# First version of a raw Bass DLRM tower: indirect embedding gather, a two-layer CIN over shifted field products, and a three-layer top MLP, pipelined over five engines

A Trainium2 kernel in raw Bass, reviewed for correctness before it was run.

## The reference

~~~python
import numpy as np
import jax
import jax.numpy as jnp
def _softmax(x, axis=-1):
    return jax.nn.softmax(x, axis=axis)
def _gelu(x):
    return jax.nn.gelu(x, approximate=True)
def _silu(x):
    return jax.nn.silu(x)
def _sigmoid(x):
    return jax.nn.sigmoid(x)
def _layernorm(x, axis=-1, eps=1e-05):
    m = jnp.mean(x, axis=axis, keepdims=True)
    v = jnp.var(x, axis=axis, keepdims=True)
    return (x - m) / jnp.sqrt(v + eps)
def _scatter_add(tgt, idx, src, axis=0):
    return tgt.at[idx].add(src)
def _segment_sum(src, seg, n):
    return jax.ops.segment_sum(src, seg, n)
kernel_name = 'mk_dlrm_tower_d1_rec_r8_d69d74'
def setup_inputs(seed: int=0):
    np.random.seed(seed)
    _w = jnp.asarray
    def _rec_inputs():
        import jax
        import jax.numpy as jnp
        _tk = jax.random.key(seed)
        dense_ctx = jax.random.normal(jax.random.fold_in(_tk, 190), (1024, 16), jnp.float32)
        ids = jnp.stack([jax.random.randint(jax.random.fold_in(_tk, 200 + f), (1024,), 0, v, jnp.int32) for f, v in enumerate([12500, 1250, 125000, 1000, 1250, 12500, 12500, 1000, 1250, 12500, 1250, 1000, 1000, 125000, 12500, 1000, 1250, 12500, 1250, 12500, 1000, 125000, 1250, 1000, 12500, 1250, 1250, 1000, 1000, 1000, 1000, 1000])], axis=1)
        tbl_0 = 0.05 * jax.random.normal(jax.random.fold_in(_tk, 500 + 0), (12500, 64), jnp.float32)
        tbl_1 = 0.05 * jax.random.normal(jax.random.fold_in(_tk, 500 + 1), (1250, 64), jnp.float32)
        tbl_2 = 0.05 * jax.random.normal(jax.random.fold_in(_tk, 500 + 2), (125000, 64), jnp.float32)
        tbl_3 = 0.05 * jax.random.normal(jax.random.fold_in(_tk, 500 + 3), (1000, 64), jnp.float32)
        tbl_4 = 0.05 * jax.random.normal(jax.random.fold_in(_tk, 500 + 4), (1250, 64), jnp.float32)
        tbl_5 = 0.05 * jax.random.normal(jax.random.fold_in(_tk, 500 + 5), (12500, 64), jnp.float32)
        tbl_6 = 0.05 * jax.random.normal(jax.random.fold_in(_tk, 500 + 6), (12500, 64), jnp.float32)
        tbl_7 = 0.05 * jax.random.normal(jax.random.fold_in(_tk, 500 + 7), (1000, 64), jnp.float32)
        tbl_8 = 0.05 * jax.random.normal(jax.random.fold_in(_tk, 500 + 8), (1250, 64), jnp.float32)
        tbl_9 = 0.05 * jax.random.normal(jax.random.fold_in(_tk, 500 + 9), (12500, 64), jnp.float32)
        tbl_10 = 0.05 * jax.random.normal(jax.random.fold_in(_tk, 500 + 10), (1250, 64), jnp.float32)
        tbl_11 = 0.05 * jax.random.normal(jax.random.fold_in(_tk, 500 + 11), (1000, 64), jnp.float32)
        tbl_12 = 0.05 * jax.random.normal(jax.random.fold_in(_tk, 500 + 12), (1000, 64), jnp.float32)
        tbl_13 = 0.05 * jax.random.normal(jax.random.fold_in(_tk, 500 + 13), (125000, 64), jnp.float32)
        tbl_14 = 0.05 * jax.random.normal(jax.random.fold_in(_tk, 500 + 14), (12500, 64), jnp.float32)
        tbl_15 = 0.05 * jax.random.normal(jax.random.fold_in(_tk, 500 + 15), (1000, 64), jnp.float32)
        tbl_16 = 0.05 * jax.random.normal(jax.random.fold_in(_tk, 500 + 16), (1250, 64), jnp.float32)
        tbl_17 = 0.05 * jax.random.normal(jax.random.fold_in(_tk, 500 + 17), (12500, 64), jnp.float32)
        tbl_18 = 0.05 * jax.random.normal(jax.random.fold_in(_tk, 500 + 18), (1250, 64), jnp.float32)
        tbl_19 = 0.05 * jax.random.normal(jax.random.fold_in(_tk, 500 + 19), (12500, 64), jnp.float32)
        tbl_20 = 0.05 * jax.random.normal(jax.random.fold_in(_tk, 500 + 20), (1000, 64), jnp.float32)
        tbl_21 = 0.05 * jax.random.normal(jax.random.fold_in(_tk, 500 + 21), (125000, 64), jnp.float32)
        tbl_22 = 0.05 * jax.random.normal(jax.random.fold_in(_tk, 500 + 22), (1250, 64), jnp.float32)
        tbl_23 = 0.05 * jax.random.normal(jax.random.fold_in(_tk, 500 + 23), (1000, 64), jnp.float32)
        tbl_24 = 0.05 * jax.random.normal(jax.random.fold_in(_tk, 500 + 24), (12500, 64), jnp.float32)
        tbl_25 = 0.05 * jax.random.normal(jax.random.fold_in(_tk, 500 + 25), (1250, 64), jnp.float32)
        tbl_26 = 0.05 * jax.random.normal(jax.random.fold_in(_tk, 500 + 26), (1250, 64), jnp.float32)
        tbl_27 = 0.05 * jax.random.normal(jax.random.fold_in(_tk, 500 + 27), (1000, 64), jnp.float32)
        tbl_28 = 0.05 * jax.random.normal(jax.random.fold_in(_tk, 500 + 28), (1000, 64), jnp.float32)
        tbl_29 = 0.05 * jax.random.normal(jax.random.fold_in(_tk, 500 + 29), (1000, 64), jnp.float32)
        tbl_30 = 0.05 * jax.random.normal(jax.random.fold_in(_tk, 500 + 30), (1000, 64), jnp.float32)
        tbl_31 = 0.05 * jax.random.normal(jax.random.fold_in(_tk, 500 + 31), (1000, 64), jnp.float32)
        _rk = jax.random.fold_in(_tk, 7)
        W_top1 = 0.0693375 * jax.random.normal(jax.random.fold_in(_tk, 801), (208, 512), jnp.float32)
        W_top2 = 0.0441942 * jax.random.normal(jax.random.fold_in(_tk, 802), (512, 256), jnp.float32)
        W_top3 = 0.0625 * jax.random.normal(jax.random.fold_in(_tk, 803), (256, 1), jnp.float32)
        b_top1 = jnp.zeros((512,), jnp.float32)
        b_top2 = jnp.zeros((256,), jnp.float32)
        return (dense_ctx, ids, tbl_0, tbl_1, tbl_2, tbl_3, tbl_4, tbl_5, tbl_6, tbl_7, tbl_8, tbl_9, tbl_10, tbl_11, tbl_12, tbl_13, tbl_14, tbl_15, tbl_16, tbl_17, tbl_18, tbl_19, tbl_20, tbl_21, tbl_22, tbl_23, tbl_24, tbl_25, tbl_26, tbl_27, tbl_28, tbl_29, tbl_30, tbl_31, W_top1, b_top1, W_top2, b_top2, W_top3)
    dense_ctx, ids, tbl_0, tbl_1, tbl_2, tbl_3, tbl_4, tbl_5, tbl_6, tbl_7, tbl_8, tbl_9, tbl_10, tbl_11, tbl_12, tbl_13, tbl_14, tbl_15, tbl_16, tbl_17, tbl_18, tbl_19, tbl_20, tbl_21, tbl_22, tbl_23, tbl_24, tbl_25, tbl_26, tbl_27, tbl_28, tbl_29, tbl_30, tbl_31, W_top1, b_top1, W_top2, b_top2, W_top3 = _rec_inputs()
    def _L0_rec_setup():
        import jax, jax.numpy as jnp
        import numpy as np
        B, F_SIZE, DIM = (256, 32, 64)
        LAYER_SIZES = (128, 128)
        def _cin_forward(inputs, Ws, bs):
            batch, _, dim = inputs.shape
            x0 = inputs
            h = inputs
            finals = []
            n_layers = len(Ws)
            for i in range(n_layers):
                H = h.shape[1]
                M = x0.shape[1]
                z = jnp.einsum('bhd,bmd->bhmd', h, x0).reshape(batch, H * M, dim)
                out = jnp.einsum('bcd,oc->bod', z, Ws[i]) + bs[i][None, :, None]
                out = jax.nn.relu(out)
                size = Ws[i].shape[0]
                if i != n_layers - 1:
                    h = out[:, :size // 2, :]
                    finals.append(out[:, size // 2:, :])
                else:
                    finals.append(out)
            result = jnp.concatenate(finals, axis=1)
            return jnp.sum(result, axis=-1)
        key = jax.random.key(seed)
        k1, k2, k3 = jax.random.split(key, 3)
        inputs = jax.random.normal(k1, (B, F_SIZE, DIM), dtype=jnp.float32)
        W0 = jax.random.normal(k2, (128, F_SIZE * F_SIZE), dtype=jnp.float32) * 0.03
        b0 = jnp.zeros((128,), dtype=jnp.float32)
        W1 = jax.random.normal(k3, (128, 64 * F_SIZE), dtype=jnp.float32) * 0.03
        b1 = jnp.zeros((128,), dtype=jnp.float32)
        return {'inputs': inputs, 'W0': W0, 'b0': b0, 'W1': W1, 'b1': b1}
    _L0_rec_all = _L0_rec_setup()
    _L0_rec_in = {k: v for k, v in _L0_rec_all.items() if k in ('W0', 'b0', 'W1', 'b1')}
    del _L0_rec_all
    return {'dense_ctx': dense_ctx, 'ids': ids, 'tbl_0': tbl_0, 'tbl_1': tbl_1, 'tbl_2': tbl_2, 'tbl_3': tbl_3, 'tbl_4': tbl_4, 'tbl_5': tbl_5, 'tbl_6': tbl_6, 'tbl_7': tbl_7, 'tbl_8': tbl_8, 'tbl_9': tbl_9, 'tbl_10': tbl_10, 'tbl_11': tbl_11, 'tbl_12': tbl_12, 'tbl_13': tbl_13, 'tbl_14': tbl_14, 'tbl_15': tbl_15, 'tbl_16': tbl_16, 'tbl_17': tbl_17, 'tbl_18': tbl_18, 'tbl_19': tbl_19, 'tbl_20': tbl_20, 'tbl_21': tbl_21, 'tbl_22': tbl_22, 'tbl_23': tbl_23, 'tbl_24': tbl_24, 'tbl_25': tbl_25, 'tbl_26': tbl_26, 'tbl_27': tbl_27, 'tbl_28': tbl_28, 'tbl_29': tbl_29, 'tbl_30': tbl_30, 'tbl_31': tbl_31, 'W_top1': W_top1, 'b_top1': b_top1, 'W_top2': W_top2, 'b_top2': b_top2, 'W_top3': W_top3, 'L0_rec_W0': _L0_rec_in['W0'], 'L0_rec_b0': _L0_rec_in['b0'], 'L0_rec_W1': _L0_rec_in['W1'], 'L0_rec_b1': _L0_rec_in['b1']}
def reference(dense_ctx, ids, tbl_0, tbl_1, tbl_2, tbl_3, tbl_4, tbl_5, tbl_6, tbl_7, tbl_8, tbl_9, tbl_10, tbl_11, tbl_12, tbl_13, tbl_14, tbl_15, tbl_16, tbl_17, tbl_18, tbl_19, tbl_20, tbl_21, tbl_22, tbl_23, tbl_24, tbl_25, tbl_26, tbl_27, tbl_28, tbl_29, tbl_30, tbl_31, W_top1, b_top1, W_top2, b_top2, W_top3, L0_rec_W0, L0_rec_b0, L0_rec_W1, L0_rec_b1):
    import jax
    import jax.numpy as jnp
    def _L0_rec_ref(inputs, W0, b0, W1, b1):
        import jax, jax.numpy as jnp
        import numpy as np
        B, F_SIZE, DIM = (256, 32, 64)
        LAYER_SIZES = (128, 128)
        def _cin_forward(inputs, Ws, bs):
            batch, _, dim = inputs.shape
            x0 = inputs
            h = inputs
            finals = []
            n_layers = len(Ws)
            for i in range(n_layers):
                H = h.shape[1]
                M = x0.shape[1]
                z = jnp.einsum('bhd,bmd->bhmd', h, x0).reshape(batch, H * M, dim)
                out = jnp.einsum('bcd,oc->bod', z, Ws[i]) + bs[i][None, :, None]
                out = jax.nn.relu(out)
                size = Ws[i].shape[0]
                if i != n_layers - 1:
                    h = out[:, :size // 2, :]
                    finals.append(out[:, size // 2:, :])
                else:
                    finals.append(out)
            result = jnp.concatenate(finals, axis=1)
            return jnp.sum(result, axis=-1)
        return _cin_forward(inputs, (W0, W1), (b0, b1))
    e = jnp.stack([tbl_0[ids[:, 0]], tbl_1[ids[:, 1]], tbl_2[ids[:, 2]], tbl_3[ids[:, 3]], tbl_4[ids[:, 4]], tbl_5[ids[:, 5]], tbl_6[ids[:, 6]], tbl_7[ids[:, 7]], tbl_8[ids[:, 8]], tbl_9[ids[:, 9]], tbl_10[ids[:, 10]], tbl_11[ids[:, 11]], tbl_12[ids[:, 12]], tbl_13[ids[:, 13]], tbl_14[ids[:, 14]], tbl_15[ids[:, 15]], tbl_16[ids[:, 16]], tbl_17[ids[:, 17]], tbl_18[ids[:, 18]], tbl_19[ids[:, 19]], tbl_20[ids[:, 20]], tbl_21[ids[:, 21]], tbl_22[ids[:, 22]], tbl_23[ids[:, 23]], tbl_24[ids[:, 24]], tbl_25[ids[:, 25]], tbl_26[ids[:, 26]], tbl_27[ids[:, 27]], tbl_28[ids[:, 28]], tbl_29[ids[:, 29]], tbl_30[ids[:, 30]], tbl_31[ids[:, 31]]], axis=1)
    z = _L0_rec_ref(e, L0_rec_W0, L0_rec_b0, L0_rec_W1, L0_rec_b1)
    z = z.reshape(z.shape[0], -1)
    h = jnp.concatenate([z, dense_ctx], axis=1)
    h = jnp.maximum(h @ W_top1 + b_top1, 0.0)
    h = jnp.maximum(h @ W_top2 + b_top2, 0.0)
    y = h @ W_top3
    return y
_drawn_inputs = setup_inputs
def setup_inputs(seed=0):
    import zlib
    import numpy as np
    out = dict(_drawn_inputs(seed))
    spreads = {'b_top1': (0.0, 2.0),
     'b_top2': (0.0, 2.0),
     'L0_rec_b0': (0.0, 0.1),
     'L0_rec_b1': (0.0, 0.611)}
    factors = {'tbl_0': 8.0,
     'tbl_1': 8.0,
     'tbl_2': 8.0,
     'tbl_3': 8.0,
     'tbl_4': 8.0,
     'tbl_5': 8.0,
     'tbl_6': 8.0,
     'tbl_7': 8.0,
     'tbl_8': 8.0,
     'tbl_9': 8.0,
     'tbl_10': 8.0,
     'tbl_11': 8.0,
     'tbl_12': 8.0,
     'tbl_13': 8.0,
     'tbl_14': 8.0,
     'tbl_15': 8.0,
     'tbl_16': 8.0,
     'tbl_17': 8.0,
     'tbl_18': 8.0,
     'tbl_19': 8.0,
     'tbl_20': 8.0,
     'tbl_21': 8.0,
     'tbl_22': 8.0,
     'tbl_23': 8.0,
     'tbl_24': 8.0,
     'tbl_25': 8.0,
     'tbl_26': 8.0,
     'tbl_27': 8.0,
     'tbl_28': 8.0,
     'tbl_29': 8.0,
     'tbl_30': 8.0,
     'tbl_31': 8.0,
     'L0_rec_W0': 8.0,
     'L0_rec_W1': 7.99,
     'dense_ctx': 21.508}
    for name, (base, spread) in spreads.items():
        noise = np.random.default_rng([zlib.crc32(name.encode()), seed]).standard_normal(out[name].shape)
        drawn = base * np.exp(spread * noise) if base else spread * noise
        out[name] = jnp.asarray(drawn.astype(out[name].dtype))
    for name, factor in factors.items():
        out[name] = (out[name] * factor).astype(out[name].dtype)
    return out
~~~

## The kernel

A first version; none has passed the check yet.

The kernel gathers 32 embedding rows per sample and writes each 16-sample chunk twice to DRAM, so that cyclic field shifts become plain row windows when the chunk is loaded back. VectorE forms products of fields with shifted fields, and TensorE contracts them with permuted CIN weights. Layer 0 uses the symmetry of the pairs, so it needs only five product tiles. ScalarE applies bias and relu, replicates the hidden half for layer 1 and sums over the embedding dimension with `accum_out`. Chunks alternate parity, a ring of seven product buffers joins VectorE to TensorE, and the top MLP runs once at the end.

~~~python
import numpy as np
import concourse.bass as bass
from concourse import mybir
from contextlib import ExitStack
FIELDS, DIM, BATCH, OUTS = 32, 64, 1024, 128
HID = OUTS // 2
GROUPS = 128 // FIELDS
CHUNK = 16
COLS = CHUNK * DIM
CHUNKS = BATCH // CHUNK
PER_GROUP = CHUNK // GROUPS
SHIFTS = FIELDS // GROUPS
FULL0 = FIELDS // 2 // GROUPS
REST0 = FIELDS // 2
TILES0 = FULL0 + 1
TILES1 = 2 * SHIFTS
EARLY1 = TILES1 // 2
PER_CHUNK = TILES0 + TILES1
RING = 7
BANK = 512
BANKS = COLS // BANK
T1, T2 = 512, 256
DENSE = 16
def dlrm_tower(nc, ids, table_base, tables, dense, w0_im, w0_mi, b0, w1, b1, wt1, bt1, wt2, bt2, wt3, out):
    f32, i32 = mybir.dt.float32, mybir.dt.int32
    ALU, ACT = mybir.AluOpType, mybir.ActivationFunctionType
    ctx = ExitStack()
    with ctx:
        def sb(name, shape, dt=f32):
            return ctx.enter_context(nc.sbuf_tensor(name, shape, dt))
        def ps(name, shape):
            return ctx.enter_context(nc.psum_tensor(name, shape, f32))
        def sem(name):
            return ctx.enter_context(nc.semaphore(name))
        x_dram = nc.dram_tensor("x_twice", [CHUNKS, 2, FIELDS, COLS], f32, kind="Internal").ap()
        ids_sb = sb("ids_sb", [128, CHUNKS * PER_GROUP], i32)
        base_sb = sb("base_sb", [128, 1], i32)
        rows_sb = [sb(f"rows_sb{p}", [128, PER_GROUP], i32) for p in range(2)]
        gath = [sb(f"gath{p}", [128, PER_GROUP * DIM]) for p in range(2)]
        x4 = [sb(f"x4_{p}", [128, COLS]) for p in range(2)]
        shifts = [sb(f"shifts{p}", [128, SHIFTS, COLS]) for p in range(2)]
        h4 = [sb(f"h4_{p}", [128, 2, COLS]) for p in range(2)]
        prod = [sb(f"prod{r}", [128, COLS]) for r in range(RING)]
        relu_out = sb("relu_out", [128, DIM])
        w0_sb = sb("w0_sb", [128, TILES0, OUTS])
        w0_mi_sb = sb("w0_mi_sb", [128, TILES0, OUTS])
        w1_sb = sb("w1_sb", [128, TILES1, OUTS])
        b0_sb = sb("b0_sb", [128, 1])
        b1_sb = sb("b1_sb", [128, 1])
        sum0 = sb("sum0", [128, BATCH])
        sum1 = sb("sum1", [128, BATCH])
        dense_sb = sb("dense_sb", [DENSE, BATCH])
        wt1_s0 = sb("wt1_s0", [OUTS - HID, T1])
        wt1_s1 = sb("wt1_s1", [OUTS, T1])
        wt1_d = sb("wt1_d", [DENSE, T1])
        bt1_sb = sb("bt1_sb", [128, T1 // 128])
        wt2_sb = sb("wt2_sb", [128, T1 // 128, T2])
        bt2_sb = sb("bt2_sb", [128, T2 // 128])
        wt3_sb = sb("wt3_sb", [128, T2 // 128])
        top1 = sb("top1", [128, T1 // 128, BATCH])
        top2 = sb("top2", [128, T2 // 128, BATCH])
        y_sb = sb("y_sb", [1, BATCH])
        acc0 = ps("acc0", [128, COLS])
        acc1 = [ps(f"acc1_{p}", [128, COLS]) for p in range(2)]
        acc_top = ps("acc_top", [128, BATCH])
        ids_in = sem("ids_in")
        cin_w_in = sem("cin_w_in")
        bias_in = sem("bias_in")
        top_w_in = sem("top_w_in")
        rows_ready = sem("rows_ready")
        w0_ready = sem("w0_ready")
        gathered = [sem(f"gathered{p}") for p in range(2)]
        stored = [sem(f"stored{p}") for p in range(2)]
        front_in = [sem(f"front_in{p}") for p in range(2)]
        back_in = [sem(f"back_in{p}") for p in range(2)]
        prod_ready = sem("prod_ready")
        prod_used = sem("prod_used")
        acc0_ready = sem("acc0_ready")
        acc0_free = sem("acc0_free")
        acc1_ready = sem("acc1_ready")
        acc1_free = sem("acc1_free")
        h_ready = sem("h_ready")
        top_ready = sem("top_ready")
        top_free = sem("top_free")
        y_out = sem("y_out")
        def number(c):
            return c[0] * 2 + c[1]
        def after(c):
            return (c[0], 1) if c[1] == 0 else (c[0] + 1, 0)
        LAST = CHUNKS - 1
        def at0(c, t):
            first = isinstance(c[0], int) and number(c) == 0
            return t if first else number(c) * PER_CHUNK + (TILES0 + EARLY1 - PER_CHUNK + t)
        def at1(c, j):
            last = isinstance(c[0], int) and number(c) == LAST
            return number(c) * PER_CHUNK + (TILES0 + j + (TILES0 if j >= EARLY1 and not last else 0))
        def slot(first, c, j):
            if isinstance(c[0], int):
                return first(c, j) % RING
            return first((3, c[1]), j) % RING
        def steps(engine, step, tail):
            for n in range(2):
                step((0, n), True)
            with engine.Fori(1, CHUNKS // 2 - 1) as half:
                for parity in range(2):
                    step((half, parity), False)
            step((CHUNKS // 2 - 1, 0), False)
            tail((CHUNKS // 2 - 1, 1))
        TOP1_GROUPS = T1 // 128 * (BATCH // BANK)
        TOP2_GROUPS = T2 // 128 * (BATCH // BANK)
        TOP_GROUPS = TOP1_GROUPS + TOP2_GROUPS + BATCH // BANK
        def top_groups():
            halves = [slice(n * BANK, (n + 1) * BANK) for n in range(BATCH // BANK)]
            for m in range(T1 // 128):
                out_rows = slice(m * 128, (m + 1) * 128)
                for h in halves:
                    yield (top1[:, m, h], [(wt1_s0[:, out_rows], sum0[0:OUTS - HID, h]),
                                           (wt1_s1[:, out_rows], sum1[:, h]),
                                           (wt1_d[:, out_rows], dense_sb[:, h])], ACT.Relu, bt1_sb[:, m:m + 1], 128)
            for m in range(T2 // 128):
                out_rows = slice(m * 128, (m + 1) * 128)
                for h in halves:
                    yield (top2[:, m, h], [(wt2_sb[:, k, out_rows], top1[:, k, h]) for k in range(T1 // 128)],
                           ACT.Relu, bt2_sb[:, m:m + 1], 128)
            for h in halves:
                yield (y_sb[:, h], [(wt3_sb[:, k:k + 1], top2[:, k, h]) for k in range(T2 // 128)],
                       ACT.Copy, None, 1)
        block = ctx.enter_context(nc.Block())
        @block.gpsimd
        def _(pool):
            pool.wait_ge(ids_in, 32)
            def gather(c, first):
                p = c[1]
                if not first:
                    pool.wait_ge(stored[p], c[0] * (16 * GROUPS))
                pool.tensor_tensor(rows_sb[p][:, :], ids_sb[:, bass.ds(number(c) * PER_GROUP, PER_GROUP)],
                                   base_sb[:, 0:1].to_broadcast([128, PER_GROUP]), ALU.add).then_inc(rows_ready, 1)
                pool.wait_ge(rows_ready, number(c) + 1)
                for j in range(PER_GROUP):
                    pool.indirect_dma_start(
                        gath[p][:, j * DIM:(j + 1) * DIM], None, tables,
                        bass.IndirectOffsetOnAxis(ap=rows_sb[p][:, j:j + 1], axis=0),
                    ).then_inc(gathered[p], 16)
            steps(pool, gather, lambda c: gather(c, False))
        @block.sync
        def _(sp):
            sp.dma_start(ids_sb[:, :], ids).then_inc(ids_in, 16)
            sp.dma_start(base_sb[:, :], table_base).then_inc(ids_in, 16)
            sp.dma_start(w0_sb[:, :, :], w0_im).then_inc(cin_w_in, 16)
            sp.dma_start(w0_mi_sb[:, :, :], w0_mi).then_inc(cin_w_in, 16)
            sp.dma_start(w1_sb[:, :, :], w1).then_inc(cin_w_in, 16)
            sp.dma_start(b0_sb[:, :], b0).then_inc(bias_in, 16)
            sp.dma_start(b1_sb[:, :], b1).then_inc(bias_in, 16)
            def store(c):
                p = c[1]
                sp.wait_ge(gathered[p], c[0] * (16 * PER_GROUP) + 16 * PER_GROUP)
                w = PER_GROUP * DIM
                for g in range(GROUPS):
                    src = gath[p][g * FIELDS:(g + 1) * FIELDS, :].rearrange("f (a n) -> f a n", a=1)\
                        .to_broadcast([FIELDS, 2, w])
                    dst = x_dram[bass.ds(number(c), 1), :, :, g * w:(g + 1) * w].rearrange("a r f n -> (a f) r n")
                    sp.dma_start(dst, src).then_inc(stored[p], 16)
            def load(c, first):
                p = c[1]
                sp.wait_ge(stored[p], c[0] * (16 * GROUPS) + 16 * GROUPS)
                x = x_dram[bass.ds(number(c), 1), :, :, :].rearrange("a r f n -> (a r f) n")
                if not first:
                    sp.wait_ge(prod_ready, at1((c[0] - 1, p), 2 * TILES0 - 1) + 1)
                def group(g, lo, hi):
                    src = x[g + GROUPS * lo:g + GROUPS * lo + FIELDS, :]
                    rows = bass.AP(src.tensor, src.offset, [[COLS, FIELDS], [GROUPS * COLS, hi - lo], [1, COLS]])
                    return shifts[p][g * FIELDS:(g + 1) * FIELDS, lo:hi, :], rows
                for g in range(GROUPS):
                    sp.dma_start(x4[p][g * FIELDS:(g + 1) * FIELDS, :], x[0:FIELDS, :]).then_inc(front_in[p], 16)
                for g in range(GROUPS):
                    sp.dma_start(*group(g, 0, TILES0)).then_inc(front_in[p], 16)
                if not first:
                    sp.wait_ge(prod_ready, at1((c[0] - 1, p), TILES1 - 1) + 1)
                for g in range(GROUPS):
                    sp.dma_start(*group(g, TILES0, SHIFTS)).then_inc(back_in[p], 16)
            store((0, 0))
            def step(c, first):
                store(after(c))
                load(c, first)
            steps(sp, step, lambda c: load(c, False))
            sp.dma_start(dense_sb[:, :], dense).then_inc(top_w_in, 16)
            sp.dma_start(wt1_s0[:, :], wt1[0:OUTS - HID, :]).then_inc(top_w_in, 16)
            sp.dma_start(wt1_s1[:, :], wt1[OUTS - HID:2 * OUTS - HID, :]).then_inc(top_w_in, 16)
            sp.dma_start(wt1_d[:, :], wt1[2 * OUTS - HID:, :]).then_inc(top_w_in, 16)
            sp.dma_start(wt2_sb[:, :, :], wt2).then_inc(top_w_in, 16)
            sp.dma_start(wt3_sb[:, :], wt3).then_inc(top_w_in, 16)
            sp.dma_start(bt1_sb[:, :], bt1).then_inc(top_w_in, 16)
            sp.dma_start(bt2_sb[:, :], bt2).then_inc(top_w_in, 16)
            sp.wait_ge(top_free, TOP_GROUPS)
            sp.dma_start(out.rearrange("b a -> a b"), y_sb[:, :]).then_inc(y_out, 16)
            sp.wait_ge(y_out, 16)
        @block.vector
        def _(dve):
            dve.wait_ge(cin_w_in, 48)
            for lo, hi, t0, t1 in ((FIELDS, 2 * FIELDS, 0, 1), (2 * FIELDS, 128, 0, 1), (0, 128, 1, FULL0),
                                   (0, REST0, FULL0, TILES0)):
                part = w0_sb[lo:hi, t0:t1, :]
                dve.tensor_tensor(part, part, w0_mi_sb[lo:hi, t0:t1, :], ALU.add).then_inc(w0_ready, 1)
            def layer0(c, first):
                p = c[1]
                dve.wait_ge(front_in[p], c[0] * (16 * 2 * GROUPS) + 16 * 2 * GROUPS)
                for t in range(TILES0):
                    rows = 128 if t < FULL0 else REST0
                    if not first or at0(c, t) >= RING:
                        dve.wait_ge(prod_used, at0(c, t) - (RING - 1))
                    r = slot(at0, c, t)
                    dve.tensor_tensor(prod[r][0:rows, :], x4[p][0:rows, :], shifts[p][0:rows, t, :],
                                      ALU.mult).then_inc(prod_ready, 1)
            def layer1(c, first, lo, hi):
                p = c[1]
                for j in range(lo, hi):
                    if j == 0:
                        dve.wait_ge(h_ready, number(c) + 1)
                    if j == 2 * TILES0:
                        dve.wait_ge(back_in[p], c[0] * (16 * GROUPS) + 16 * GROUPS)
                    if not first or at1(c, j) >= RING:
                        dve.wait_ge(prod_used, at1(c, j) - (RING - 1))
                    r = slot(at1, c, j)
                    dve.tensor_tensor(prod[r][:, :], h4[p][:, j % 2, :], shifts[p][:, j // 2, :],
                                      ALU.mult).then_inc(prod_ready, 1)
            layer0((0, 0), True)
            def step(c, first):
                layer1(c, first, 0, EARLY1)
                layer0(after(c), first and c[1] == 0)
                layer1(c, first, EARLY1, TILES1)
            steps(dve, step, lambda c: layer1(c, False, 0, TILES1))
        @block.tensor
        def _(pe):
            pe.wait_ge(cin_w_in, 48)
            pe.wait_ge(w0_ready, 4)
            def layer0(c, first):
                if not first:
                    pe.wait_ge(acc0_free, number(c))
                for t in range(TILES0):
                    rows = 128 if t < FULL0 else REST0
                    pe.wait_ge(prod_ready, at0(c, t) + 1)
                    r = slot(at0, c, t)
                    for n in range(BANKS):
                        last = pe.matmul(acc0[:, n * BANK:(n + 1) * BANK], w0_sb[0:rows, t, :],
                                         prod[r][0:rows, n * BANK:(n + 1) * BANK],
                                         start=t == 0, stop=t == TILES0 - 1)
                    last.then_inc(prod_used, 1)
            def layer1(c, first, lo, hi):
                p = c[1]
                if lo == 0 and not first:
                    pe.wait_ge(acc1_free, number(c) - 1)
                for j in range(lo, hi):
                    pe.wait_ge(prod_ready, at1(c, j) + 1)
                    r = slot(at1, c, j)
                    for n in range(BANKS):
                        last = pe.matmul(acc1[p][:, n * BANK:(n + 1) * BANK], w1_sb[:, j, :],
                                         prod[r][:, n * BANK:(n + 1) * BANK],
                                         start=j == 0, stop=j == TILES1 - 1)
                    last.then_inc(prod_used, 1)
            layer0((0, 0), True)
            def step(c, first):
                layer1(c, first, 0, EARLY1)
                layer0(after(c), False)
                layer1(c, first, EARLY1, TILES1)
            steps(pe, step, lambda c: layer1(c, False, 0, TILES1))
            pe.wait_ge(top_w_in, 16 * 8)
            pe.wait_ge(acc0_free, CHUNKS)
            pe.wait_ge(acc1_free, CHUNKS)
            for n, (_, pairs, _, _, m) in enumerate(top_groups()):
                if n >= 2:
                    pe.wait_ge(top_free, n - 1)
                if n == TOP1_GROUPS or n == TOP1_GROUPS + TOP2_GROUPS:
                    pe.wait_ge(top_free, n)
                dst = acc_top[0:m, n % 2 * BANK:(n % 2 + 1) * BANK]
                for i, (w, x) in enumerate(pairs):
                    last = pe.matmul(dst, w, x, start=i == 0, stop=i == len(pairs) - 1)
                last.then_inc(top_ready, 1)
        @block.scalar
        def _(act):
            act.wait_ge(bias_in, 32)
            def sums(acc, bias, to, c, free):
                for b in range(CHUNK):
                    last = act.activation(relu_out[:, :], acc[:, b * DIM:(b + 1) * DIM], ACT.Relu,
                                          bias=bias[:, 0:1],
                                          accum_out=to[:, bass.ds(number(c) * CHUNK + b, 1)])
                last.then_inc(free, 1)
            def read0(c, first):
                p = c[1]
                act.wait_ge(prod_used, at0(c, TILES0 - 1) + 1)
                if not first:
                    act.wait_ge(prod_ready, at1((c[0] - 1, p), TILES1 - 1) + 1)
                for half in range(2):
                    lo = HID + half * FIELDS
                    for g in range(GROUPS):
                        last = act.activation(h4[p][g * FIELDS:(g + 1) * FIELDS, half, :],
                                              acc0[lo:lo + FIELDS, :], ACT.Relu, bias=b0_sb[lo:lo + FIELDS, 0:1])
                last.then_inc(h_ready, 1)
                sums(acc0, b0_sb, sum0, c, acc0_free)
            read0((0, 0), True)
            def step(c, first):
                read0(after(c), first and c[1] == 0)
                act.wait_ge(prod_used, at1(c, TILES1 - 1) + 1)
                sums(acc1[c[1]], b1_sb, sum1, c, acc1_free)
            def tail(c):
                act.wait_ge(prod_used, at1(c, TILES1 - 1) + 1)
                sums(acc1[c[1]], b1_sb, sum1, c, acc1_free)
            steps(act, step, tail)
            act.wait_ge(top_w_in, 16 * 8)
            for n, (to, _, func, bias, m) in enumerate(top_groups()):
                act.wait_ge(top_ready, n + 1)
                src = acc_top[0:m, n % 2 * BANK:(n % 2 + 1) * BANK]
                if bias is None:
                    act.activation(to, src, func).then_inc(top_free, 1)
                else:
                    act.activation(to, src, func, bias=bias).then_inc(top_free, 1)
def kernel(**inputs):
    import concourse.bacc as bacc
    from concourse.bass_utils import run_bass_kernel_spmd
    a = {k: np.asarray(v) for k, v in inputs.items()}
    names = [f"tbl_{f}" for f in range(FIELDS)]
    tables = np.concatenate([a[n] for n in names], axis=0)
    starts = np.cumsum([0] + [a[n].shape[0] for n in names[:-1]]).astype(np.int32)
    ids = a["ids"].reshape(CHUNKS, GROUPS, PER_GROUP, FIELDS).transpose(1, 3, 0, 2).reshape(128, -1)
    base = np.tile(starts, GROUPS).reshape(128, 1)
    i = np.arange(FIELDS)
    order = np.r_[HID:OUTS, 0:HID]
    w0 = a["L0_rec_W0"].reshape(OUTS, FIELDS, FIELDS)[order]
    w1 = a["L0_rec_W1"].reshape(OUTS, 2, FIELDS, FIELDS)
    def tile0(w, swap):
        t = np.empty((GROUPS, FIELDS, TILES0, OUTS), w.dtype)
        for s in range(GROUPS * TILES0):
            m = (i + s) % FIELDS
            t[s % GROUPS, :, s // GROUPS, :] = (w[:, m, i] if swap else w[:, i, m]).T
        return t.reshape(128, TILES0, OUTS)
    t1 = np.empty((GROUPS, FIELDS, SHIFTS, 2, OUTS), w1.dtype)
    for s in range(FIELDS):
        for half in range(2):
            t1[s % GROUPS, :, s // GROUPS, half, :] = w1[:, half, i, (i + s) % FIELDS].T
    arrays = {
        "ids": ids, "table_base": base, "tables": tables, "dense": a["dense_ctx"].T,
        "w0_im": tile0(w0, False), "w0_mi": tile0(w0, True), "b0": a["L0_rec_b0"][order].reshape(128, 1),
        "w1": t1.reshape(128, TILES1, OUTS), "b1": a["L0_rec_b1"].reshape(128, 1),
        "wt1": a["W_top1"], "bt1": a["b_top1"].reshape(-1, 128).T,
        "wt2": a["W_top2"].reshape(-1, 128, T2).transpose(1, 0, 2), "bt2": a["b_top2"].reshape(-1, 128).T,
        "wt3": a["W_top3"].reshape(-1, 128).T,
    }
    nc = bacc.Bacc("TRN2", target_bir_lowering=False, num_devices=1)
    arrays = {f"in_{k}": np.ascontiguousarray(v) for k, v in arrays.items()}
    args = [nc.dram_tensor(k, v.shape, mybir.dt.from_np(v.dtype), kind="ExternalInput").ap()
            for k, v in arrays.items()]
    out = nc.dram_tensor("out_y", (BATCH, 1), mybir.dt.float32, kind="ExternalOutput").ap()
    dlrm_tower(nc, *args, out)
    r = run_bass_kernel_spmd(nc, [arrays], core_ids=[0])
    return r.results[0]["out_y"]
~~~

## The check

The check is the build for the chip, then a run in the instruction-level simulator with its race detector on. The run must end, and the outputs must be finite and agree with the reference within bounds. The ways it can end:

A. it passes
B. a data race: two accesses to the same memory (SBUF, PSUM or DRAM) that nothing orders, a PSUM bank conflict among them
C. a semaphore race: a wait that different increments can meet, or an increment or clear that is not ordered with a wait and can change what the wait sees
D. deadlock or hang: instructions wait on each other for ever, whether the build finds the cycle, the simulator stops, or the run times out
E. NaN or inf turns up in an output or on the way
F. wrong values: finite, but they differ from the reference by more than the check allows
G. a read of memory that was never written or still holds another tile's data, or an access out of bounds
H. the build refuses the kernel: no space, an operand or instruction that the hardware rules do not allow, or a check of the builder such as low-precision accumulation
I. the chip stops the program with an error

## The review, before the run

**Product numbering.** Everything hangs on `at0` and `at1`. VectorE issues chunk 0 layer 0 at 0..4, chunk 0 early layer 1 at 5..12, chunk 1 layer 0 at 13..17 and chunk 0 late layer 1 at 18..25. The formulas give `at0(1,0)=21-8=13`, `at1(0,8)=5+8+5=18` and `at1(1,0)=26`. For the last chunk, `at1(63,0)=1328` follows `at1(62,15)=1327`, and the total is 1344. TensorE walks the same order.

**Product ring.** Position q waits for `prod_used` ≥ q-6, so q-7 has been consumed. One loop trip covers 42 positions, a multiple of 7, so `first((3, c[1]), j) % RING` is right on every trip.

**`x4` and `shifts`.** The front reload overwrites `x4` and shift tiles 0..4. It waits for `at1((c[0] - 1, p), 2 * TILES0 - 1) + 1`, that is j=9, the last reader of tile 4. The back reload waits for j=15. VectorE waits for `front_in` (128 per chunk) and, at j=10, for `back_in` (64 per chunk). No later round can add to either semaphore before VectorE has passed its wait.

**Gather and store.** `gath[p]` and `rows_sb[p]` are rewritten only after `stored[p]` reaches 64·c[0]. Those stores waited for all four gathers. `rows_ready` orders the index add before the indirect DMA. Each chunk has its own part of `x_dram`, and its load waits for the full store count.

**`h4`.** ScalarE waits for j=15 of two chunks earlier before rewriting it. VectorE waits for `h_ready`.

**PSUM.** The four tensors take 2+4+2 = 8 banks. Layer 0 of chunk n waits for `acc0_free` ≥ n, and layer 1 waits for `acc1_free` ≥ n-1, which covers chunk n-2. ScalarE reads only after the `prod_used` count of the final tile. The Trainium skill's TensorE page says matmuls complete in program order, so an increment on the second bank's matmul covers the first. Each bank gets its own `start`. `acc_top` alternates banks, with `top_free` ≥ n-1 and full waits at groups 8 and 12.

**Deadlock.** Every wait points back to earlier work. SP stores chunk n+1 before loading chunk n, but that store needs only the gather. ScalarE's `read0(n+1)` needs layer 0 of n+1, which needs `acc0_free` ≥ n+1 from `read0(n)`. Final counts match: 64 and 64 frees, 14 top groups, and 8·16 on `top_w_in`.

**Layout.** Tile t, group g holds shift 4t+g, and the highest row read is 62 of 64. Shift 0 keeps the single weight, because the add skips partitions 0..31 of tile 0. Shift 16 uses only 16 rows. `order` moves the hidden rows to 64..127, consistent with `lo = HID + half * FIELDS`, the bias and `sum0[0:OUTS - HID]`. `wt1` splits as 64, 128 and 16.

**Space and numerics.** SBUF comes to about 182 KiB per partition, under the roughly 208 KiB the SBUF page calls usable. All arithmetic but the int32 index add is fp32, and row indices stay far below 2^24. Engine operands start at partitions 0, 32, 64 or 96 with permitted spans. Every word read has been written.

**Doubtful places.**
- `relu_out` is rewritten by each `sums` activation with no semaphore between writes. Nothing reads it, and the PSUM page describes ScalarE's queue as strict FIFO, so only a detector that flags same-engine write-after-write would object.
- `bass.AP(src.tensor, src.offset, ...)` rebuilds a pattern from a slice made with `bass.ds(number(c), 1)`. If the register part of the slice is not in `offset`, loop chunks would read the wrong block.
- `rearrange("a r f n -> (a f) r n")` merges non-adjacent dims, which is legal only because a is 1.
- `accum_out` takes a register offset 64 times per loop body.

The hand-built `bass.AP` deserves the least trust. `relu_out` comes next.

Chances: A 0.62, B 0.11, C 0.03, D 0.03, E 0.01, F 0.07, G 0.02, H 0.10, I 0.01.

Forecast: A

## The result

The version failed with a data race.

~~~text
RaceCondition: Single-core race (core 0)
WRITE(relu_out) without proper synchronization with prior op WRITE(relu_out) which is Activation instruction #9, but this WRITE is only synchronized with Activation instructions through #0.
Prior Instruction I-1393 : ACT Activation out=[dt.float32@relu_out_set:[[64, 128], [1, 64]], dt.float32@sum0_set:[[1024, 128], [1, 1]]] in=[dt.float32@acc0_set:[[1024, 128], [1, 64]], dt.float32@b0_sb_set:[[1, 128], [1, 1]], 1, 0] func=ActivationFunctionType.Relu 
Current Instruction I-1394 : ACT Activation out=[dt.float32@relu_out_set:[[64, 128], [1, 64]], dt.float32@sum0_set+1:[[1024, 128], [1, 1]]] in=[dt.float32@acc0_set+64:[[1024, 128], [1, 64]], dt.float32@b0_sb_set:[[1, 128], [1, 1]], 1, 0] func=ActivationFunctionType.Relu 
~~~

## The repair

A later version passed the same check. Against the failing version:

~~~diff
--- before.py
+++ after.py
@@ -41,13 +41,12 @@
         shifts = [sb(f"shifts{p}", [128, SHIFTS, COLS]) for p in range(2)]
         h4 = [sb(f"h4_{p}", [128, 2, COLS]) for p in range(2)]
         prod = [sb(f"prod{r}", [128, COLS]) for r in range(RING)]
-        relu_out = sb("relu_out", [128, DIM])
         w0_sb = sb("w0_sb", [128, TILES0, OUTS])
         w0_mi_sb = sb("w0_mi_sb", [128, TILES0, OUTS])
         w1_sb = sb("w1_sb", [128, TILES1, OUTS])
         b0_sb = sb("b0_sb", [128, 1])
         b1_sb = sb("b1_sb", [128, 1])
-        sum0 = sb("sum0", [128, BATCH])
+        sum0 = sb("sum0", [OUTS - HID, BATCH])
         sum1 = sb("sum1", [128, BATCH])
         dense_sb = sb("dense_sb", [DENSE, BATCH])
         wt1_s0 = sb("wt1_s0", [OUTS - HID, T1])
@@ -114,7 +113,7 @@
             for m in range(T1 // 128):
                 out_rows = slice(m * 128, (m + 1) * 128)
                 for h in halves:
-                    yield (top1[:, m, h], [(wt1_s0[:, out_rows], sum0[0:OUTS - HID, h]),
+                    yield (top1[:, m, h], [(wt1_s0[:, out_rows], sum0[:, h]),
                                            (wt1_s1[:, out_rows], sum1[:, h]),
                                            (wt1_d[:, out_rows], dense_sb[:, h])], ACT.Relu, bt1_sb[:, m:m + 1], 128)
             for m in range(T2 // 128):
@@ -136,6 +135,7 @@
                 pool.tensor_tensor(rows_sb[p][:, :], ids_sb[:, bass.ds(number(c) * PER_GROUP, PER_GROUP)],
                                    base_sb[:, 0:1].to_broadcast([128, PER_GROUP]), ALU.add).then_inc(rows_ready, 1)
                 pool.wait_ge(rows_ready, number(c) + 1)
+                pool.nop(nofuse=True)
                 for j in range(PER_GROUP):
                     pool.indirect_dma_start(
                         gath[p][:, j * DIM:(j + 1) * DIM], None, tables,
@@ -279,9 +279,10 @@
         def _(act):
             act.wait_ge(bias_in, 32)
             def sums(acc, bias, to, c, free):
+                rows = to.shape[0]
                 for b in range(CHUNK):
-                    last = act.activation(relu_out[:, :], acc[:, b * DIM:(b + 1) * DIM], ACT.Relu,
-                                          bias=bias[:, 0:1],
+                    part = acc[0:rows, b * DIM:(b + 1) * DIM]
+                    last = act.activation(part, part, ACT.Relu, bias=bias[0:rows, 0:1],
                                           accum_out=to[:, bass.ds(number(c) * CHUNK + b, 1)])
                 last.then_inc(free, 1)
             def read0(c, first):
~~~

## Which parts matter

Each of these was run through the same check:

- the repair without its part at lines 44 to 44 (from `relu_out = sb("relu_out", [128, DIM])`) of the failing version: passed the check
- the repair without its part at lines 117 to 117 (from `yield (top1[:, m, h], [(wt1_s0[:, out_rows], sum0[0:OUTS - HID, h]),`) of the failing version: passed the check
- the repair without its part at lines 139 to 139 (from `for j in range(PER_GROUP):`) of the failing version: passed the check
- only the part of the repair at lines 50 to 50 (from `sum0 = sb("sum0", [128, BATCH])`) of the failing version: was refused by the build ("AssertionError: activation accum_out partition size mismatch: AP[0] has 64 partitions, AP[1] has 128 partitions /   line 278, in dlrm_tower: @block.scalar /   line 299, in _: read0((0, 0), True)")
- only the part of the repair at lines 117 to 117 (from `yield (top1[:, m, h], [(wt1_s0[:, out_rows], sum0[0:OUTS - HID, h]),`) of the failing version: was refused by the build ("AssertionError: matmul contraction dimension (K) mismatch: lhsT has 64, rhs has 128 /   line 352, in kernel: dlrm_tower(nc, *args, out) /   line 232, in dlrm_tower: @block.tensor")
- only the part of the repair at lines 282 to 284 (from `for b in range(CHUNK):`) of the failing version: failed with a data race ("RaceCondition: Single-core race (core 0) / WRITE(acc0) without proper synchronization with prior op READ(acc0) which is Activation instruction #4, but this WRITE is only synchronized with Activation instructions through #0. / Prior Instruction I-1388 : ACT Activation out=[dt.float32@h4_0_set+196608:[[2048, 32], [1, 1024]]] in=[dt.float32@acc0_set+65536:[[1024, 32], [1, 1024]], dt.float32@b0_sb_set+64:[[1, 32], [1, 1]], 1, 0] func=ActivationFunctionType.Relu ")

## Why

**The fault.** `sums` runs one activation per sample of a chunk, and all 16 send their elementwise result to the same place: `act.activation(relu_out[:, :], acc[:, b * DIM:(b + 1) * DIM], ACT.Relu,`. Of the two outputs only `accum_out` moves, one column per `b`. The only increment is `last.then_inc(free, 1)` after the loop, and ScalarE waits for nothing inside it. Fifteen times per call a full write of `relu_out` follows another with no semaphore between them.

**How the message comes about.** `read0((0, 0), True)` first issues 2 × 4 = 8 activations into `h4`, which are ScalarE's activations 1 to 8. Activation 9 is `b = 0` of `sums`; its accumulator goes to `sum0_set`. The next is `b = 1`, with `sum0_set+1` and input `acc0_set+64`. These are the tool's prior and current instructions.

Up to then ScalarE has waited only for `bias_in`, raised by DMAs, and for `prod_used`, raised by TensorE. For this first chunk neither follows from a finished activation. The checker therefore credits ScalarE with knowing its own activations only "through #0". Issue order on ScalarE does not count here as order between two writes.

The same gap exists between calls. `sums(acc1[c[1]], ...)` starts after a `prod_used` count that does not depend on the preceding `sums(acc0, ...)`. The detector stopped earlier, so no run shows this.

**What removes it.** The part at lines 282 to 284 writes each result back over its own input, `act.activation(part, part, ACT.Relu, ...)`. Each `b` has its own columns and `acc0` and `acc1` are separate tensors, so no two activations write the same bytes before the accumulator is freed. TensorE overwrites it only after `acc0_free` or `acc1_free`.

That part alone fails with a new race. With `sum0` still 128 rows, `rows = to.shape[0]` is 128, so the in-place write covers rows 64 to 127 of `acc0`. The `h4` activations have just read those rows, and the tool names activation 4 (`half` 0, `g` 3, input `acc0_set+65536`, which is row 64).

Line 50 closes this. `sum0 = sb("sum0", [OUTS - HID, BATCH])` makes `rows` 64 for layer 0, so only rows 0 to 63 are written, and the `h4` reads start at `lo = HID`. Nothing is lost, because the top MLP uses only `sum0[0:OUTS - HID, h]`. Layer 1 keeps 128 rows safely, since nothing but `sums` reads `acc1`.

Line 50 alone is refused: `accum_out` would have 64 partitions against an output of 128. The two parts belong together.

**What does not matter to the check.** The repair passes with any one of these three left out: the dropping of `relu_out`, the change at line 117, and `pool.nop(nofuse=True)`. With 64 rows, `sum0[0:OUTS - HID, h]` and `sum0[:, h]` are the same slice. The line 117 part alone is refused because the 128-row `sum0` then meets 64-row weights.

**Cure or silence.** The overlapping write is gone, not hidden behind a wait. The smallest repair the evidence supports is line 50 with lines 282 to 284. That pair with none of the other three parts was not run. A wait after each activation would be another way to order the writes; not run.

## On a chip

By the code, probably no harm: nothing reads `relu_out`, so it does not matter which write lands last, and the sums go to separate columns through `accum_out`. This rests on the code alone; no run on a chip is shown.

## The review in hindsight

The review found the place and then discounted it: "Nothing reads it, and the PSUM page describes ScalarE's queue as strict FIFO, so only a detector that flags same-engine write-after-write would object." The check runs a race detector, so that conditional was the question to settle. The review left it open, gave B 0.11 and forecast A.

FIFO issue says when instructions start, not that an earlier write has finished. The Trainium skill's page "VectorE: DVE Perf Modes" measures same-engine reads after writes going stale without a semaphore, on VectorE and for a ScalarE accumulator output. Program order is thus a weak ground for closing a hazard.

The code offered a contrast. Other buffers written again, such as `prod`, `h4`, `x4` and `gath`, have a wait before the rewrite. `relu_out` has none between the activations of a call, and listing what ScalarE had waited for before `b = 1` (`bias_in` and `prod_used`) shows that no activation of its own is covered.

"The hand-built `bass.AP` deserves the least trust" put the doubt in the wrong place: the passing version leaves those lines unchanged.

## What to carry to other kernels

In raw multi-engine code under a race detector, a scratch output that nobody reads is still memory. List every part of a buffer that one engine other than TensorE writes twice and find between the writes an explicit drain of that engine or a wait that depends on the first one having finished; issue order on ScalarE did not count here. When a discarded result is redirected onto another buffer to avoid the overlap, check the rows and columns of the new target against earlier accesses, reads by the same engine included: the in-place write alone raced with the `h4` reads until it was cut to 64 rows.
